# A change to a kernel

A Trainium2 kernel in raw Bass. Each change is traced through the code before it is run; then its result is given, and at the end why.

## The inputs

From the reference program:

~~~python
kernel_name = 'mk_seq_preln_d1_jaxref_r4_f01435'
_drawn_inputs = setup_inputs
def setup_inputs(seed: int=0):
    np.random.seed(seed)
    _w = jnp.asarray
    def _L0_attn_setup():
        import jax, jax.numpy as jnp
        import numpy as np
        BLOCK_H = 32
        BLOCK_W = 32
        N_FEAT = 1024
        K_FEAT = 1024
        key = jax.random.key(seed)
        k1, k2, k3 = jax.random.split(key, 3)
        data = jax.random.normal(k1, (4, 256, K_FEAT), dtype=jnp.float32)
        weight = jax.random.normal(k2, (N_FEAT, K_FEAT), dtype=jnp.float32) * 0.02
        nb, kb = (N_FEAT // BLOCK_H, K_FEAT // BLOCK_W)
        block_pattern = jax.random.randint(k3, (nb, kb), 0, 2, dtype=jnp.int32)
        mask = jnp.repeat(jnp.repeat(block_pattern, BLOCK_H, axis=0), BLOCK_W, axis=1)
        return {'data': data, 'weight': weight, 'mask': mask}
    _L0_attn_in = _L0_attn_setup()
    def _L0_ffn_setup():
        import jax, jax.numpy as jnp
        import numpy as np
        TOP_K = 2
        key = jax.random.key(seed)
        k0, k1, k2 = jax.random.split(key, 3)
        B, S, D, H, E = (4, 512, 1024, 1024, 8)
        sc = 1.0 / np.sqrt(D).astype(np.float32)
        x = jax.random.normal(k0, (B, S, D), dtype=jnp.float32)
        W_gate = jax.random.normal(k1, (D, E), dtype=jnp.float32) * sc
        b_gate = jnp.zeros((E,), dtype=jnp.float32)
        W_e = jax.random.normal(k2, (E, D, H), dtype=jnp.float32) * sc
        b_e = jnp.zeros((E, H), dtype=jnp.float32)
        return {'x': x, 'W_gate': W_gate, 'b_gate': b_gate, 'W_e': W_e, 'b_e': b_e}
    _L0_ffn_in = _L0_ffn_setup()
    _d = {'L0_attn_data': _L0_attn_in['data'], 'L0_attn_weight': _L0_attn_in['weight'], 'L0_attn_mask': _L0_attn_in['mask'], 'L0_ffn_W_gate': _L0_ffn_in['W_gate'], 'L0_ffn_b_gate': _L0_ffn_in['b_gate'], 'L0_ffn_W_e': _L0_ffn_in['W_e'], 'L0_ffn_b_e': _L0_ffn_in['b_e']}
    _x0 = _d['L0_attn_data']
    _d['L0_attn_data'] = jax.random.normal(jax.random.fold_in(jax.random.key(seed), 1), (4, 512, 1024), dtype=_x0.dtype)
    del _x0
    return _d
def setup_inputs(seed=0):
    import zlib
    import numpy as np
    out = dict(_drawn_inputs(seed))
    spreads = {'L0_ffn_b_gate': (0.0, 0.1), 'L0_ffn_b_e': (0.0, 0.1)}
    factors = {}
    for name, (base, spread) in spreads.items():
        noise = np.random.default_rng([zlib.crc32(name.encode()), seed]).standard_normal(out[name].shape)
        drawn = base * np.exp(spread * noise) if base else spread * noise
        out[name] = jnp.asarray(drawn.astype(out[name].dtype))
    for name, factor in factors.items():
        out[name] = (out[name] * factor).astype(out[name].dtype)
    return out
~~~

## The kernel

This version passes the check below. Parts that the changes do not touch are left out, as marked.

~~~python
from contextlib import ExitStack
import concourse.bass as bass
from concourse import mybir
F32 = mybir.dt.float32
F32R = mybir.dt.float32r
F16 = mybir.dt.float16
I32 = mybir.dt.int32
ALU = mybir.AluOpType
ACT = mybir.ActivationFunctionType
AX = mybir.AxisListType
P = 128
EPS = 1e-5
TOP_K = 2
HI, LO = 0, 1
GATHER, ADD = 0, 1
PASSES = [(HI, HI), (HI, LO), (LO, HI)]
class Chain:
    def __init__(self, sem, steps=1, base=0):
        self.sem, self.steps, self.base = sem, steps, base
    def done(self, instruction):
        instruction.then_inc(self.sem, 1)
    def wait(self, engine, block, step=None, alone=None):
        value = self.base + block * self.steps + (self.steps if step is None else step)
        if not isinstance(value, int) or value > 0:
            engine.wait_ge(self.sem, value)
            if alone is not None and not isinstance(value, int):
                engine.sem_inc(alone, 1)
class Landings:
    def __init__(self, sems):
        self.sems = sems
    def done(self, instruction, parity):
        instruction.then_inc(self.sems[parity], 16)
    def wait(self, engine, parity, half):
        value = 16 * half + 16
        if not isinstance(value, int) or value > 0:
            engine.wait_ge(self.sems[parity], value)
def pipeline(engine, stages, n):
    stages = [(s[0], s[1], s[2] if len(s) > 2 else 0) for s in stages]
    leads = [lead for _, lead, _ in stages]
    first, last = -max(leads), n - min(leads)
    start = -min(leads) + 2
    turns = (n - max(leads) - start) // 2
    def peeled(lo, hi):
        for i in range(lo, hi):
            for stage, lead, from_block in stages:
                b = i + lead
                if from_block <= b < n:
                    stage(b, b % 2, b // 2)
    if turns < 2:
        peeled(first, last)
        return
    peeled(first, start)
    with engine.Fori(0, turns) as j:
        for u in range(2):
            for stage, lead, _ in stages:
                base = start + u + lead
                stage(2 * j + base, base % 2, j + base // 2)
    peeled(start + 2 * turns, last)
def build(nc, data, weight, mask, w_gate, b_gate, w_e, b_e, out):
    N_TOK, D = data.shape
    N_EXP, _, H = w_e.shape
    KT = D // P
    NB = N_TOK // P
    HALF = 512
    NH = H // HALF
    NT = D // P
    SUB = 32
    NSUB = D // SUB
    JB = N_TOK // P
    NC = N_EXP * JB
    N_BLOCKS = (TOP_K * N_TOK + N_EXP * (P - 1)) // P
    assert D == 1024 and H == D and weight.shape == (D, D) and NC == P and N_EXP == 8
    HD = D // 2
    ctx = ExitStack()
    with ctx:
        x2_rows = nc.dram_tensor("x2_rows", (N_TOK, D), F32, kind="Internal").ap()
        split_bias = nc.dram_tensor("split_bias", (N_EXP, 2, H), F32, kind="Internal").ap()
        cursor = [(nc.sbuf_base + 63) // 64 * 64]
        def at(name, shape, dt, offset):
            return nc.alloc_sbuf_tensor_at(name, shape, dt, offset=offset)
        def sb(name, shape, dt):
            size = 1
            for s in shape[1:]:
                size *= s
            size *= 2 if dt == F16 else 4
            t = at(name, shape, dt, cursor[0])
            cursor[0] += (size + 31) // 32 * 32
            return t
# ... lines 89 to 92 left out
        mask_stage = at("mask_stage", [P, NT, D], I32, slot_base + NT * D * 4)
        wT = at("wT", [P, 2, KT, D], F32R, slot_base + slot_bytes)
        raw = sb("raw", [P, 2, H], F32)
        bias_slot = sb("bias_slot", [2, 2, H], F32R)
        xb = sb("xb", [P, 2, D], F32)
        xr_offset = cursor[0]
        xr = sb("xr", [P, 2, D], F32)
        xT = sb("xT", [P, 2, 2, KT, P], F32R)
        bias_hl = at("bias_hl", [N_EXP, 2, H], F32R, cursor[0])
        x2 = sb("x2", [P, 2, D], F32)
        bias_raw = at("bias_raw", [N_EXP, H], F32, cursor[0])
        x2T = sb("x2T", [P, KT, P], F32)
        ident = sb("ident", [P, P], F32)
        group = sb("group", [P, P], F32)
        msum = sb("msum", [P, NT, NSUB], F32)
        emask = sb("emask", [P, NT, NSUB], F32)
        tri = sb("tri", [P, P], F16)
        ones16 = sb("ones16", [P, P], F16)
        ones_bias = sb("ones_bias", [2, P], F32R)
        lane = sb("lane", [P, P], F16)
        lane_first = sb("lane_first", [P, JB], F32)
        tri_e = sb("tri_e", [P, N_EXP, N_EXP], F32)
# ... lines 115 to 139 left out
        end, cursor[0] = cursor[0], xr_offset
# ... lines 141 to 150 left out
        slot_of = sb("slot_of", [P, N_BLOCKS], I32)
        ready_of = sb("ready_of", [P, N_BLOCKS], I32)
        through = sb("through", [P, N_EXP], I32)
        assert cursor[0] <= xr_offset + 2 * D * 4 and end <= nc.sbuf_usable_end
        def ps(name, shape, dt=F32):
            return ctx.enter_context(nc.psum_tensor(name, shape, dt))
        psT = ps("psT", [P, 2, KT, P])
        psO = ps("psO", [P, NH, HALF])
        psG = ps("psG", [P, HALF])
        psN = ps("psN", [P, 2, N_EXP])
        psQ = psT[:, 1, 0, :]
        def sem(name):
            return ctx.enter_context(nc.semaphore(name))
        def chain(name, steps=1):
            return Chain(sem(name), steps)
        def landings(name):
            return Landings([sem(name + "_even"), sem(name + "_odd")])
        s_void = sem("s_void")
        s_const, s_vconst, s_small = sem("s_const"), chain("s_vconst"), sem("s_small")
        c_bsplit, s_bstore = chain("c_bsplit"), sem("s_bstore")
        s_w = [sem(f"s_w{r}") for r in range(NT)]
        s_m = [sem(f"s_m{r}") for r in range(NT)]
        l_x, l_xr, l_raw, l_raw0, l_bias = (landings(n) for n in ("l_x", "l_xr", "l_raw", "l_raw0", "l_bias"))
# ... lines 174 to 176 left out
        c_msum, c_em, c_wm, c_wlo = chain("c_msum"), chain("c_em"), chain("c_wm"), chain("c_wlo")
        c_group, c_wt, c_whi = chain("c_group"), chain("c_wt"), chain("c_whi")
        c_st1, c_ln1, c_t1, c_xhi, c_xlo = chain("c_st1", 3), chain("c_ln1"), chain("c_t1"), chain("c_xhi"), chain("c_xlo")
        c_mm, c_res, c_st2, c_ln2 = chain("c_mm", NH), chain("c_res", NH), chain("c_st2", 3), chain("c_ln2")
        c_rs = [chain("c_rs1", 2), chain("c_rs2", 2)]
        c_t2, c_x2T, c_gate = chain("c_t2"), chain("c_x2T"), chain("c_gate")
        c_top, c_pos, c_hot, c_ids, c_queue = chain("c_top", 9), chain("c_pos"), chain("c_hot", 8), chain("c_ids"), chain("c_queue")
        c_tab_d, c_tab_p = chain("c_tab_d"), chain("c_tab_p")
        c_hi0, c_lo0, c_split = chain("c_hi0"), chain("c_lo0"), chain("c_split", 2)
        c_turn, c_rhi, c_rlo, c_half = chain("c_turn"), chain("c_rhi", 2), chain("c_rlo"), Chain(sem("c_half"), NH, NH)
        c_tok = [chain("c_tok_gather"), chain("c_tok_add")]
        c_out = chain("c_out", NH)
        block = ctx.enter_context(nc.Block())
        NCONST = 18
        @block.sync
        def _(eng):
            def load_x(t, p, h):
                c_t1.wait(eng, t - 2)
                l_x.done(eng.dma_start(xb[:, p, :], data[bass.ds(t * P, P), :]), p)
            def load_residual(t, p, h):
                l_x1.wait(eng, p, h - 1)
                c_ln2.wait(eng, t - 2, alone=s_void)
                l_xr.done(eng.dma_start(xr[:, p, :], data[bass.ds(t * P, P), :]), p)
            def store_x1(t, p, h):
                c_res.wait(eng, t)
                l_x1.done(eng.dma_start(out[bass.ds(t * P, P), :], xr[:, p, :]), p)
            def store_x2(t, p, h):
                c_ln2.wait(eng, t)
                l_x2.done(eng.dma_start(x2_rows[bass.ds(t * P, P), :], x2[:, p, :]), p)
            def load_piece(t, p, h):
                c_lo0.wait(eng, t - 2, alone=s_void)
                l_raw0.done(eng.dma_start(raw[:, p, 0:HALF], w_e[0, bass.ds(h * P, P), p * HALF:(p + 1) * HALF]), p)
            def load_chunk(e, kt, q):
                c_split.wait(eng, KT + 2 * q + kt % 2 - 2)
                l_raw.done(eng.dma_start(raw[:, kt % 2, :], w_e[bass.ds(e, 1), kt * P:(kt + 1) * P, :]
                                         .rearrange("e p h -> p (e h)")), kt % 2)
            def load_bias(e, s):
                l_bias.done(eng.dma_start(bias_slot[:, s, :].bitcast(F32),
                                          split_bias[bass.ds(e, 1), :, :].rearrange("e a h -> (e a) h")), s)
            load_x(0, 0, 0)
            load_x(1, 1, 0)
            for r in range(NT):
                rows = slice(r * P, (r + 1) * P)
                eng.dma_start(mask_stage[:, r, :], mask[rows, :]).then_inc(s_m[r], 16)
                eng.dma_start(w_stage[:, r, :], weight[rows, :]).then_inc(s_w[r], 16)
            eng.wait_ge(s_const, NCONST)
            eng.dma_start(out[N_TOK:N_TOK + P, :], raw[:, 0, :]).then_inc(s_spare, 16)
            eng.wait_ge(s_spare, 16)
            c_bsplit.wait(eng, 1)
            eng.dma_start(split_bias, bias_hl[:, :, :].bitcast(F32)).then_inc(s_bstore, 16)
            pipeline(eng, [(load_residual, 0), (store_x1, -1), (load_piece, 0), (load_x, 3, 2), (store_x2, -1)], NB)
            eng.wait_ge(s_bstore, 16)
            load_bias(0, 0)
            for p in range(2):
                c_lo0.wait(eng, NB - 2 + p)
            for kt in range(KT):
                load_chunk(1, kt, kt // 2)
            load_bias(1, 1)
            with eng.Fori(1, N_EXP // 2) as g:
                for s in range(2):
                    for kt in range(KT):
                        load_chunk(2 * g + s, kt, KT * g + (s - 1) * KT // 2 + kt // 2)
                    load_bias(2 * g + s, s)
        @block.tensor
        def _(eng):
            def products(psum, p, moving, before_last=None):
                n = 0
                for a, b in PASSES:
                    for kt in range(KT):
                        last = eng.matmul(psum, xT[:, p, a, kt, :], moving(b, kt),
                                          start=(n == 0), stop=(n == len(PASSES) * KT - 1 and before_last is None))
                        n += 1
                if before_last is not None:
                    last = before_last()
                return last
            def group_sums(r):
                c_msum.wait(eng, r)
                c_em.wait(eng, r - 1)
                c_group.done(eng.matmul(psG[:, 0:NSUB], group[:], msum[:, r, :], start=True, stop=True))
            def transpose_w(r):
                c_wm.wait(eng, r)
                c_whi.wait(eng, r - 2)
                c_wlo.wait(eng, r - 2)
                for kt in range(KT):
                    last = eng.transpose(psT[:, r % 2, kt, :], w_stage[:, r, kt * P:(kt + 1) * P], ident[:])
                c_wt.done(last)
            def transpose_x(t, p, h):
                c_ln1.wait(eng, t)
                c_xlo.wait(eng, t - 1)
                for kt in range(KT):
                    last = eng.transpose(psT[:, 0, kt, :], xb[:, p, kt * P:(kt + 1) * P], ident[:])
                c_t1.done(last)
            def project_half(n):
                def project(t, p, h):
                    c_xlo.wait(eng, t)
                    c_res.wait(eng, t - 1, n + 1)
                    c_mm.done(products(psO[:, n, :], p, lambda part, kt: wT[:, part, kt, n * HALF:(n + 1) * HALF]))
                return project
            def transpose_x2(t, p, h):
                c_ln2.wait(eng, t)
                c_queue.wait(eng, t - 3)
                for kt in range(KT):
                    last = eng.transpose(psT[:, 1, kt, :], x2[:, p, kt * P:(kt + 1) * P], ident[:])
                c_t2.done(last)
            def gate(t, p, h):
                c_x2T.wait(eng, t)
                c_top.wait(eng, t - 1, 1)
                for kt in range(KT):
                    last = eng.matmul(psG[:, 0:N_EXP], x2T[:, kt, :], wg[:, kt, :], start=(kt == 0), stop=(kt == KT - 1))
                c_gate.done(last)
            def places(t, p, h):
                c_top.wait(eng, t)
                c_hot.wait(eng, t - 1, 2)
                eng.matmul(psN[:, 0, :], tri[:], chosen[:], start=True, stop=True)
                c_pos.done(eng.matmul(psN[:, 1, :], ones16[:], chosen[:], start=True, stop=True))
            def enqueue(t, p, h):
                c_hot.wait(eng, t)
                c_queue.wait(eng, t - 1)
                for e in range(N_EXP):
                    last = eng.matmul(psQ[:, e * JB:(e + 1) * JB], row_hot[:, e, :], blk_tok[:, e, :], start=True, stop=True)
                c_ids.done(last)
            eng.wait_ge(s_const, NCONST)
            transpose_x(0, 0, 0)
            group_sums(0)
            for r in range(NT):
                if r + 1 < NT:
                    group_sums(r + 1)
                if r == 0:
                    c_xlo.wait(eng, 0)
                if r == NT // 2:
                    c_wlo.wait(eng, r - 1)
                    project_half(0)(0, 0, 0)
                transpose_w(r)
            c_wlo.wait(eng, NT - 1)
            eng.wait_ge(s_small, 48)
            pipeline(eng, [(project_half(0), 0, 1), (transpose_x, 1, 1), (gate, -2), (places, -3), (enqueue, -4),
                           (project_half(1), 0), (transpose_x2, -1)], NB)
            c_tab_d.wait(eng, 0, 1)
            eng.transpose(psT[:, 0, 0, :], queue[:], ident[:])
            c_tab_p.done(eng.matmul(psG[:, 0:1], act_row[:].rearrange("p e j -> p (e j)"), ident[:, 0:1], start=True, stop=True))
            c_tab_d.wait(eng, 0, 3)
            c_tab_p.done(eng.matmul(psG[:, 16:17], tri[:], act_c16[:, 0:1], start=True, stop=True))
            c_tab_d.wait(eng, 0, 8)
            eng.matmul(psG[:, 64:64 + N_BLOCKS], queueT[:], pick[:], start=True, stop=True).then_inc(c_half.sem, NH)
            c_tab_p.done(eng.matmul(psG[:, 128:128 + N_BLOCKS + N_EXP], ones16[:], meta_in[:], start=True, stop=True))
            def transpose_rows(b, p, h):
                l_gather.wait(eng, p, h)
                c_rhi.wait(eng, b - 1)
                for kt in range(KT):
                    last = eng.transpose(psT[:, 0, kt, :], x2[:, p, kt * P:(kt + 1) * P], ident[:])
                c_turn.done(last)
            def expert(b, p, h):
                s = eng.value_load(slot_of[0:1, bass.ds(b, 1)], min_val=0, max_val=1)
                ready = eng.value_load(ready_of[0:1, bass.ds(b, 1)], min_val=2 * KT, max_val=2 * KT * N_EXP)
                c_rlo.wait(eng, b)
                eng.wait_ge(c_split.sem, ready)
                for n in range(NH):
                    cols = slice(n * HALF, (n + 1) * HALF)
                    c_out.wait(eng, b - 1, n + 1)
                    moving = lambda part, kt: slots[:, bass.ds(s, 1), part, kt, cols].rearrange("p a n -> p (a n)")
                    bias = lambda: eng.matmul(psO[:, n, :], ones_bias[:, :],
                                              bias_slot[:, bass.ds(s, 1), cols].rearrange("p a n -> p (a n)"),
                                              start=False, stop=True)
                    c_half.done(products(psO[:, n, :], p, moving, bias))
            c_tab_d.wait(eng, 0, 14)
            c_lo0.wait(eng, NB - 1)
            l_bias.wait(eng, 0, 0)
            pipeline(eng, [(transpose_rows, 1), (expert, 0)], N_BLOCKS)
        @block.scalar
        def _(eng):
            eng.dma_start(bias_raw[:], b_e).then_inc(s_small, 16)
            eng.dma_start(wg[:], w_gate.rearrange("(k p) e -> p k e", p=P)).then_inc(s_small, 16)
            eng.dma_start(bg[:], b_gate.partition_broadcast(P)).then_inc(s_small, 16)
            def x_hi(t, p, h):
                c_t1.wait(eng, t)
                c_mm.wait(eng, t - 2)
                c_xhi.done(eng.activation(xT[:, p, HI, :, :], psT[:, 0, :, :], ACT.Copy))
            def x2_columns(t, p, h):
                c_t2.wait(eng, t)
                c_gate.wait(eng, t - 1)
                c_x2T.done(eng.activation(x2T[:], psT[:, 1, :, :], ACT.Copy))
            def piece_hi(t, p, h):
                l_raw0.wait(eng, p, h)
                c_hi0.done(eng.activation(slots[:, 0, HI, bass.ds(h, 1), p * HALF:(p + 1) * HALF].rearrange("p a n -> p (a n)"),
                                          raw[:, p, 0:HALF], ACT.Copy))
            x_hi(0, 0, 0)
            for r in range(NT):
                c_wt.wait(eng, r)
                c_whi.done(eng.activation(wT[:, HI, :, r * P:(r + 1) * P], psT[:, r % 2, :, :], ACT.Copy))
            eng.wait_ge(s_bstore, 16)
            pipeline(eng, [(x_hi, 1, 1), (piece_hi, 0), (x2_columns, -1)], NB)
            def rows_hi(b, p, h):
                c_turn.wait(eng, b)
                c_half.wait(eng, b - 2)
                c_rhi.done(eng.activation(xT[:, p, HI, :, :], psT[:, 0, :, :], ACT.Copy))
                c_rlo.wait(eng, b - 1)
                c_rhi.done(eng.activation(x2T[:], psT[:, 0, :, :], ACT.Copy))
            def relu_half(b, p, h):
                l_add.wait(eng, p, h - 1)
                for n in range(NH):
                    c_half.wait(eng, b, n + 1)
                    c_out.done(eng.activation(xb[:, p, n * HALF:(n + 1) * HALF], psO[:, n, :], ACT.Relu, scale=1.0 / TOP_K))
            c_mm.wait(eng, NB - 1)
            pipeline(eng, [(rows_hi, 1), (relu_half, 0)], N_BLOCKS)
        @block.vector
        def _(eng):
            eng.wait_ge(s_const, NCONST)
            s_vconst.done(eng.tensor_copy(ones_bias[:], ones16[0:2, :]))
            s_vconst.done(eng.memset(count[:], 0.0))
            s_vconst.done(eng.memset(queue[:], 0.0))
            s_vconst.done(eng.tensor_reduce(eminus[:, 0:1], upto[:], AX.X, ALU.add))
            s_vconst.wait(eng, 3)
            s_vconst.done(eng.tensor_scalar(eminus[:, 1:2], eminus[:, 0:1], -1.0, 1.0, ALU.mult, ALU.add))
            def stats(c, src, which, t, p, landed):
                landed()
                c.wait(eng, t - 1)
                for g in range(2):
                    c.done(eng.bn_stats(st[:, which, g, :], src[:, g * HD:(g + 1) * HD]))
                c.wait(eng, t, 2, alone=s_void)
                c.done(eng.bn_aggr(mv[:, which, p, :], st[:, which, :, :].rearrange("p g s -> p (g s)")))
            def normalise(c, c_which, which, src, dst, t, p):
                c_which.wait(eng, t)
                c.done(eng.tensor_scalar(dst, src, mv[:, which, p, 0:1], rs[:, which, 1:2], ALU.subtract, ALU.mult))
            def norm1(t, p, h):
                normalise(c_ln1, c_rs[0], 0, xb[:, p, :], xb[:, p, :], t, p)
            def norm2(t, p, h):
                l_x2.wait(eng, p, h - 1)
                c_t2.wait(eng, t - 2)
                normalise(c_ln2, c_rs[1], 1, xr[:, p, :], x2[:, p, :], t, p)
            def stats1(t, p, h):
                def landed():
                    l_x.wait(eng, p, h)
                    c_ln1.wait(eng, t - 2)
                stats(c_st1, xb[:, p, :], 0, t, p, landed)
            def stats2(t, p, h):
                def landed():
                    c_res.wait(eng, t)
                    c_ln2.wait(eng, t - 2)
                stats(c_st2, xr[:, p, :], 1, t, p, landed)
            def x_lo(t, p, h):
                c_xhi.wait(eng, t)
                c_xlo.done(eng.tensor_tensor(xT[:, p, LO, :, :], psT[:, 0, :, :], xT[:, p, HI, :, :].bitcast(F32), ALU.subtract))
            def residual(t, p, h):
                l_xr.wait(eng, p, h)
                for n in range(NH):
                    c_mm.wait(eng, t, n + 1)
                    cols = slice(n * HALF, (n + 1) * HALF)
                    c_res.done(eng.tensor_tensor(xr[:, p, cols], xr[:, p, cols], psO[:, n, :], ALU.add))
            def top2(t, p, h):
                c_gate.wait(eng, t)
                c_pos.wait(eng, t - 1)
# ... lines 428 to 445 left out
                c_top.done(eng.tensor_scalar(tok[:], tok[:], float(P), None, ALU.add))
            def one_hots(t, p, h):
                c_pos.wait(eng, t)
                c_hot.wait(eng, t - 1)
# ... lines 450 to 463 left out
                c_hot.done(eng.tensor_tensor(blk_tok[:], blk_hot[:],
                                             chosen_tok[:, p, :].unsqueeze(2).to_broadcast([P, N_EXP, JB]), ALU.mult))
            def add_queue(t, p, h):
                c_ids.wait(eng, t)
                c_queue.wait(eng, t - 1)
                c_queue.done(eng.tensor_tensor(queue[:], queue[:], psQ, ALU.add))
            def split_chunk(e_slot, kt, q):
                l_raw.wait(eng, kt % 2, q)
                c = KT + 2 * q + kt % 2
                c_split.done(eng.tensor_copy(slots[:, e_slot, HI, kt, :], raw[:, kt % 2, :]))
                c_split.wait(eng, c, 1)
                c_split.done(eng.tensor_tensor(slots[:, e_slot, LO, kt, :], raw[:, kt % 2, :],
                                               slots[:, e_slot, HI, kt, :].bitcast(F32), ALU.subtract))
            def split_expert(e_slot, e_half, q0):
                for kt in range(KT):
                    if kt == KT - 1:
                        l_bias.wait(eng, e_slot, e_half)
                    split_chunk(e_slot, kt, q0 + kt // 2)
            for t in range(2):
                stats1(t, t, 0)
                norm1(t, t, 0)
            x_lo(0, 0, 0)
            def w_lo(r):
                c_whi.wait(eng, r)
                here = slice(r * P, (r + 1) * P)
                c_wlo.done(eng.tensor_tensor(wT[:, LO, :, here], psT[:, r % 2, :, :], wT[:, HI, :, here].bitcast(F32), ALU.subtract))
            for r in range(NT):
                eng.wait_ge(s_m[r], 16)
                c_msum.done(eng.tensor_reduce(msum[:, r, :], mask_stage[:, r, :].rearrange("p (g s) -> p g s", s=SUB),
                                              AX.X, ALU.add))
                c_group.wait(eng, r)
                c_em.done(eng.tensor_scalar(emask[:, r, :], psG[:, 0:NSUB], 0.0, None, ALU.is_gt))
                if r > 1:
                    w_lo(r - 2)
            eng.wait_ge(s_small, 48)
            c_bsplit.done(eng.tensor_copy(bias_hl[:, HI, :], bias_raw[:]))
            c_bsplit.wait(eng, 0)
            c_bsplit.done(eng.tensor_tensor(bias_hl[:, LO, :], bias_raw[:], bias_hl[:, HI, :].bitcast(F32), ALU.subtract))
            w_lo(NT - 2)
            w_lo(NT - 1)
            eng.wait_ge(s_bstore, 16)
            pipeline(eng, [(residual, -1), (stats2, -1), (stats1, 2, 2), (norm2, -1), (norm1, 2, 2), (x_lo, 1, 1),
                           (top2, -2), (one_hots, -3), (add_queue, -4)], NB)
            c_hot.wait(eng, NB - 1)
            c_queue.wait(eng, NB - 1)
            for p in range(2):
                l_x1.wait(eng, p, NB // 2 - 1)
            c_ln2.wait(eng, NB - 1)
            tab = c_tab_d
            tab.done(eng.tensor_tensor(act_row[:], count[:].unsqueeze(2).to_broadcast([P, N_EXP, JB]),
# ... lines 514 to 531 left out
            tab.done(eng.tensor_scalar(slot_of[:], e_of[:], 1, None, ALU.bitwise_and))
            tab.done(eng.tensor_scalar(ready_of[:], e_of[:], 1.0, float(2 * KT), ALU.add, ALU.mult))
            c_mm.wait(eng, NB - 1)
            split_expert(1, 0, 0)
            tab.wait(eng, 0, 14)
            with eng.Fori(1, N_EXP // 2) as g:
                for s in range(2):
                    used = eng.value_load(through[0:1, bass.ds(2 * g + s - 2, 1)], min_val=NH, max_val=NH * (N_BLOCKS + 1))
                    eng.wait_ge(c_half.sem, used)
                    split_expert(s, g, KT * g + (s - 1) * KT // 2)
        @block.gpsimd
        def _(eng):
            def const(instruction):
                instruction.then_inc(s_const, 1)
# ... lines 546 to 552 left out
            const(eng.memset(half_neg[:], -0.5))
            eng.memset(rs[:], 0.0).then_inc(c_split.sem, 2 * KT)
            const(eng.iota(lane[:], [[1, P]], base=0, channel_multiplier=0, allow_small_or_imprecise_dtypes=True))
            const(eng.iota(lane_first[:], [[P, JB]], base=0, channel_multiplier=0, allow_small_or_imprecise_dtypes=True))
# ... lines 557 to 571 left out
            const(eng.affine_select(out=g4, in_=g4, pattern=[[SUB, P // SUB], [0, SUB]], compare_op=ALU.is_ge, fill=0.0,
                                    base=SUB - 1, channel_multiplier=-1))
            def inverse_std(which, stats_done):
                c = c_rs[which]
                def run(t, p, h):
                    c.wait(eng, t - 1)
                    (c_ln1, c_ln2)[which].wait(eng, t - 1)
                    stats_done.wait(eng, t, alone=s_void)
                    c.done(eng.tensor_scalar(rs[:, which, 0:1], mv[:, which, p, 1:2], EPS, None, ALU.add))
                    c.wait(eng, t, 1)
                    c.done(eng.tensor_tensor(rs[:, which, 1:2], rs[:, which, 0:1], half_neg[:], ALU.pow))
                return run
            def piece_lo(t, p, h):
                c_hi0.wait(eng, t)
                cols = slice(p * HALF, (p + 1) * HALF)
                c_lo0.done(eng.tensor_tensor(slots[:, 0, LO, bass.ds(h, 1), cols].rearrange("p a n -> p (a n)"), raw[:, p, 0:HALF],
                                             slots[:, 0, HI, bass.ds(h, 1), cols].rearrange("p a n -> p (a n)").bitcast(F32), ALU.subtract))
            inverse_std(0, c_st1)(0, 0, 0)
            inverse_std(0, c_st1)(1, 1, 0)
            for r in range(NT):
                c_em.wait(eng, r)
                eng.wait_ge(s_w[r], 16)
                rows = w_stage[:, r, :].rearrange("p (g s) -> p g s", s=SUB)
                c_wm.done(eng.tensor_tensor(rows, rows, emask[:, r, :].unsqueeze(2).to_broadcast([P, NSUB, SUB]), ALU.mult))
            c_wt.wait(eng, NT - 1)
            pipeline(eng, [(inverse_std(1, c_st2), -1), (inverse_std(0, c_st1), 2, 2), (piece_lo, 0)], NB)
            def set_tokens(which, b, p):
                c_tok[which].done(eng.tensor_copy(tok_at[:, which, p:p + 1], tok_of[:, bass.ds(b, 1)]))
                c_tok[which].wait(eng, b, alone=s_void)
            def by_token(which, p):
                return bass.IndirectOffsetOnAxis(ap=tok_at[:, which, p:p + 1], axis=0)
            def gather_rows(b, p, h):
                c_turn.wait(eng, b - 2)
                set_tokens(GATHER, b, p)
                l_gather.done(eng.indirect_dma_start(x2[:, p, :], None, x2_rows, by_token(GATHER, p),
                                                     bounds_check=N_TOK - 1, oob_is_err=False), p)
            def rows_lo(b, p, h):
                c_rhi.wait(eng, b)
                c_rlo.done(eng.tensor_tensor(xT[:, p, LO, :, :], x2T[:], xT[:, p, HI, :, :].bitcast(F32), ALU.subtract))
            def add_rows(b, p, h):
                if isinstance(b, int):
                    if b > 0:
                        l_add.wait(eng, 1 - p, (b - 1) // 2)
                else:
                    l_add.wait(eng, 1 - p, h if p == 1 else h - 1)
                set_tokens(ADD, b, p)
                c_out.wait(eng, b, alone=s_void)
                l_add.done(eng.indirect_dma_start(out, by_token(ADD, p), xb[:, p, :], None, bounds_check=N_TOK + P - 1,
                                                  compute_op=ALU.add), p)
            for p in range(2):
                l_x1.wait(eng, p, NB // 2 - 1)
                l_x2.wait(eng, p, NB // 2 - 1)
            eng.wait_ge(s_spare, 16)
            c_tab_d.wait(eng, 0, 12)
            pipeline(eng, [(gather_rows, 2), (rows_lo, 1), (add_rows, 0)], N_BLOCKS)
            for p in range(2):
                l_add.wait(eng, p, (N_BLOCKS - 1 - p) // 2)
_INS = ["L0_attn_data", "L0_attn_weight", "L0_attn_mask", "L0_ffn_W_gate", "L0_ffn_b_gate", "L0_ffn_W_e", "L0_ffn_b_e"]
def kernel(**inputs):
# ... lines 631 to 634 left out
    B, S, D = inputs["L0_attn_data"].shape
    arrays, args = {}, []
    for name in _INS:
# ... lines 638 to 641 left out
        args.append(nc.dram_tensor(name, a.shape, mybir.dt.from_np(a.dtype), kind="ExternalInput").ap())
    args.append(nc.dram_tensor("rows_out", (B * S + P, D), F32, kind="ExternalOutput").ap())
# ... lines 644 to 647 left out
~~~

## The check

Each version is built for the chip and then run in the instruction-level simulator with its race detector on. The run must end, and the outputs must be finite and agree with the reference within bounds. A version can fail by a data race, a semaphore race, a deadlock, NaN or inf, wrong values, a read of memory that it has not written, or a refusal by the build. The simulator fills memory that was never written with NaN and refuses most reads of bytes that still belong to an earlier tile.

## Change 1, to the kernel above

~~~diff
--- before.py
+++ after.py
@@ -74,7 +74,6 @@
     ctx = ExitStack()
     with ctx:
         x2_rows = nc.dram_tensor("x2_rows", (N_TOK, D), F32, kind="Internal").ap()
-        split_bias = nc.dram_tensor("split_bias", (N_EXP, 2, H), F32, kind="Internal").ap()
         cursor = [(nc.sbuf_base + 63) // 64 * 64]
         def at(name, shape, dt, offset):
             return nc.alloc_sbuf_tensor_at(name, shape, dt, offset=offset)
@@ -93,14 +92,12 @@
         mask_stage = at("mask_stage", [P, NT, D], I32, slot_base + NT * D * 4)
         wT = at("wT", [P, 2, KT, D], F32R, slot_base + slot_bytes)
         raw = sb("raw", [P, 2, H], F32)
-        bias_slot = sb("bias_slot", [2, 2, H], F32R)
+        bias_slot = sb("bias_slot", [P, 2, H], F32)
         xb = sb("xb", [P, 2, D], F32)
         xr_offset = cursor[0]
         xr = sb("xr", [P, 2, D], F32)
         xT = sb("xT", [P, 2, 2, KT, P], F32R)
-        bias_hl = at("bias_hl", [N_EXP, 2, H], F32R, cursor[0])
         x2 = sb("x2", [P, 2, D], F32)
-        bias_raw = at("bias_raw", [N_EXP, H], F32, cursor[0])
         x2T = sb("x2T", [P, KT, P], F32)
         ident = sb("ident", [P, P], F32)
         group = sb("group", [P, P], F32)
@@ -108,7 +105,6 @@
         emask = sb("emask", [P, NT, NSUB], F32)
         tri = sb("tri", [P, P], F16)
         ones16 = sb("ones16", [P, P], F16)
-        ones_bias = sb("ones_bias", [2, P], F32R)
         lane = sb("lane", [P, P], F16)
         lane_first = sb("lane_first", [P, JB], F32)
         tri_e = sb("tri_e", [P, N_EXP, N_EXP], F32)
@@ -159,6 +155,7 @@
         psG = ps("psG", [P, HALF])
         psN = ps("psN", [P, 2, N_EXP])
         psQ = psT[:, 1, 0, :]
+        psX = psO[:, :, :].rearrange("p n (k q) -> p (n k) q", q=P)
         def sem(name):
             return ctx.enter_context(nc.semaphore(name))
         def chain(name, steps=1):
@@ -167,7 +164,6 @@
             return Landings([sem(name + "_even"), sem(name + "_odd")])
         s_void = sem("s_void")
         s_const, s_vconst, s_small = sem("s_const"), chain("s_vconst"), sem("s_small")
-        c_bsplit, s_bstore = chain("c_bsplit"), sem("s_bstore")
         s_w = [sem(f"s_w{r}") for r in range(NT)]
         s_m = [sem(f"s_m{r}") for r in range(NT)]
         l_x, l_xr, l_raw, l_raw0, l_bias = (landings(n) for n in ("l_x", "l_xr", "l_raw", "l_raw0", "l_bias"))
@@ -185,7 +181,7 @@
         c_hi0, c_lo0, c_split = chain("c_hi0"), chain("c_lo0"), chain("c_split", 2)
         c_turn, c_rhi, c_rlo, c_half = chain("c_turn"), chain("c_rhi", 2), chain("c_rlo"), Chain(sem("c_half"), NH, NH)
         c_tok = [chain("c_tok_gather"), chain("c_tok_add")]
-        c_out = chain("c_out", NH)
+        c_out, c_seed = chain("c_out", NH), chain("c_seed", NH)
         block = ctx.enter_context(nc.Block())
         NCONST = 18
         @block.sync
@@ -211,21 +207,20 @@
                 l_raw.done(eng.dma_start(raw[:, kt % 2, :], w_e[bass.ds(e, 1), kt * P:(kt + 1) * P, :]
                                          .rearrange("e p h -> p (e h)")), kt % 2)
             def load_bias(e, s):
-                l_bias.done(eng.dma_start(bias_slot[:, s, :].bitcast(F32),
-                                          split_bias[bass.ds(e, 1), :, :].rearrange("e a h -> (e a) h")), s)
-            load_x(0, 0, 0)
-            load_x(1, 1, 0)
+                l_bias.done(eng.dma_start(bias_slot[:, s, :], b_e[bass.ds(e, 1), :].rearrange("e h -> (e h)")
+                                          .partition_broadcast(P)), s)
             for r in range(NT):
                 rows = slice(r * P, (r + 1) * P)
+                if r == 1:
+                    load_x(0, 0, 0)
+                if r == NT // 2:
+                    load_x(1, 1, 0)
                 eng.dma_start(mask_stage[:, r, :], mask[rows, :]).then_inc(s_m[r], 16)
                 eng.dma_start(w_stage[:, r, :], weight[rows, :]).then_inc(s_w[r], 16)
             eng.wait_ge(s_const, NCONST)
             eng.dma_start(out[N_TOK:N_TOK + P, :], raw[:, 0, :]).then_inc(s_spare, 16)
             eng.wait_ge(s_spare, 16)
-            c_bsplit.wait(eng, 1)
-            eng.dma_start(split_bias, bias_hl[:, :, :].bitcast(F32)).then_inc(s_bstore, 16)
             pipeline(eng, [(load_residual, 0), (store_x1, -1), (load_piece, 0), (load_x, 3, 2), (store_x2, -1)], NB)
-            eng.wait_ge(s_bstore, 16)
             load_bias(0, 0)
             for p in range(2):
                 c_lo0.wait(eng, NB - 2 + p)
@@ -239,15 +234,15 @@
                     load_bias(2 * g + s, s)
         @block.tensor
         def _(eng):
-            def products(psum, p, moving, before_last=None):
-                n = 0
-                for a, b in PASSES:
-                    for kt in range(KT):
-                        last = eng.matmul(psum, xT[:, p, a, kt, :], moving(b, kt),
-                                          start=(n == 0), stop=(n == len(PASSES) * KT - 1 and before_last is None))
-                        n += 1
-                if before_last is not None:
-                    last = before_last()
+            def one_pass(i, psum, p, moving, seeded=False):
+                a, b = PASSES[i]
+                for kt in range(KT):
+                    last = eng.matmul(psum, xT[:, p, a, kt, :], moving(b, kt), start=(i == 0 and kt == 0 and not seeded),
+                                      stop=(i == len(PASSES) - 1 and kt == KT - 1), skip_group_check=seeded)
+                return last
+            def products(*args):
+                for i in range(len(PASSES)):
+                    last = one_pass(i, *args)
                 return last
             def group_sums(r):
                 c_msum.wait(eng, r)
@@ -263,14 +258,17 @@
             def transpose_x(t, p, h):
                 c_ln1.wait(eng, t)
                 c_xlo.wait(eng, t - 1)
+                into = psX if isinstance(t, int) and t == 0 else psT[:, 0, :, :]
                 for kt in range(KT):
-                    last = eng.transpose(psT[:, 0, kt, :], xb[:, p, kt * P:(kt + 1) * P], ident[:])
+                    last = eng.transpose(into[:, kt, :], xb[:, p, kt * P:(kt + 1) * P], ident[:])
                 c_t1.done(last)
+            def w_half(n):
+                return lambda part, kt: wT[:, part, kt, n * HALF:(n + 1) * HALF]
             def project_half(n):
                 def project(t, p, h):
                     c_xlo.wait(eng, t)
                     c_res.wait(eng, t - 1, n + 1)
-                    c_mm.done(products(psO[:, n, :], p, lambda part, kt: wT[:, part, kt, n * HALF:(n + 1) * HALF]))
+                    c_mm.done(products(psO[:, n, :], p, w_half(n)))
                 return project
             def transpose_x2(t, p, h):
                 c_ln2.wait(eng, t)
@@ -292,24 +290,29 @@
             def enqueue(t, p, h):
                 c_hot.wait(eng, t)
                 c_queue.wait(eng, t - 1)
+                c_x2T.wait(eng, min(t + 2, NB - 1) if isinstance(t, int) else t + 2)
                 for e in range(N_EXP):
                     last = eng.matmul(psQ[:, e * JB:(e + 1) * JB], row_hot[:, e, :], blk_tok[:, e, :], start=True, stop=True)
                 c_ids.done(last)
             eng.wait_ge(s_const, NCONST)
-            transpose_x(0, 0, 0)
             group_sums(0)
             for r in range(NT):
                 if r + 1 < NT:
                     group_sums(r + 1)
+                transpose_w(r)
                 if r == 0:
+                    transpose_x(0, 0, 0)
+                i = r - NT // 2
+                if i == 0:
+                    c_wlo.wait(eng, r - 1)
                     c_xlo.wait(eng, 0)
-                if r == NT // 2:
-                    c_wlo.wait(eng, r - 1)
-                    project_half(0)(0, 0, 0)
-                transpose_w(r)
+                if 0 <= i < len(PASSES):
+                    last = one_pass(i, psO[:, 0, :], 0, w_half(0))
+                    if i == len(PASSES) - 1:
+                        c_mm.done(last)
             c_wlo.wait(eng, NT - 1)
-            eng.wait_ge(s_small, 48)
-            pipeline(eng, [(project_half(0), 0, 1), (transpose_x, 1, 1), (gate, -2), (places, -3), (enqueue, -4),
+            eng.wait_ge(s_small, 32)
+            pipeline(eng, [(project_half(0), 0, 1), (transpose_x, 1, 1), (enqueue, -4), (places, -3), (gate, -2),
                            (project_half(1), 0), (transpose_x2, -1)], NB)
             c_tab_d.wait(eng, 0, 1)
             eng.transpose(psT[:, 0, 0, :], queue[:], ident[:])
@@ -322,6 +325,8 @@
             def transpose_rows(b, p, h):
                 l_gather.wait(eng, p, h)
                 c_rhi.wait(eng, b - 1)
+                if isinstance(b, int) and b == 1:
+                    c_rlo.wait(eng, 0)
                 for kt in range(KT):
                     last = eng.transpose(psT[:, 0, kt, :], x2[:, p, kt * P:(kt + 1) * P], ident[:])
                 c_turn.done(last)
@@ -332,25 +337,21 @@
                 eng.wait_ge(c_split.sem, ready)
                 for n in range(NH):
                     cols = slice(n * HALF, (n + 1) * HALF)
-                    c_out.wait(eng, b - 1, n + 1)
+                    c_seed.wait(eng, b, n + 1)
                     moving = lambda part, kt: slots[:, bass.ds(s, 1), part, kt, cols].rearrange("p a n -> p (a n)")
-                    bias = lambda: eng.matmul(psO[:, n, :], ones_bias[:, :],
-                                              bias_slot[:, bass.ds(s, 1), cols].rearrange("p a n -> p (a n)"),
-                                              start=False, stop=True)
-                    c_half.done(products(psO[:, n, :], p, moving, bias))
+                    c_half.done(products(psO[:, n, :], p, moving, True))
             c_tab_d.wait(eng, 0, 14)
             c_lo0.wait(eng, NB - 1)
-            l_bias.wait(eng, 0, 0)
             pipeline(eng, [(transpose_rows, 1), (expert, 0)], N_BLOCKS)
         @block.scalar
         def _(eng):
-            eng.dma_start(bias_raw[:], b_e).then_inc(s_small, 16)
             eng.dma_start(wg[:], w_gate.rearrange("(k p) e -> p k e", p=P)).then_inc(s_small, 16)
             eng.dma_start(bg[:], b_gate.partition_broadcast(P)).then_inc(s_small, 16)
             def x_hi(t, p, h):
                 c_t1.wait(eng, t)
                 c_mm.wait(eng, t - 2)
-                c_xhi.done(eng.activation(xT[:, p, HI, :, :], psT[:, 0, :, :], ACT.Copy))
+                source = psX if isinstance(t, int) and t == 0 else psT[:, 0, :, :]
+                c_xhi.done(eng.activation(xT[:, p, HI, :, :], source, ACT.Copy))
             def x2_columns(t, p, h):
                 c_t2.wait(eng, t)
                 c_gate.wait(eng, t - 1)
@@ -359,11 +360,11 @@
                 l_raw0.wait(eng, p, h)
                 c_hi0.done(eng.activation(slots[:, 0, HI, bass.ds(h, 1), p * HALF:(p + 1) * HALF].rearrange("p a n -> p (a n)"),
                                           raw[:, p, 0:HALF], ACT.Copy))
-            x_hi(0, 0, 0)
             for r in range(NT):
                 c_wt.wait(eng, r)
                 c_whi.done(eng.activation(wT[:, HI, :, r * P:(r + 1) * P], psT[:, r % 2, :, :], ACT.Copy))
-            eng.wait_ge(s_bstore, 16)
+                if r == 0:
+                    x_hi(0, 0, 0)
             pipeline(eng, [(x_hi, 1, 1), (piece_hi, 0), (x2_columns, -1)], NB)
             def rows_hi(b, p, h):
                 c_turn.wait(eng, b)
@@ -371,21 +372,41 @@
                 c_rhi.done(eng.activation(xT[:, p, HI, :, :], psT[:, 0, :, :], ACT.Copy))
                 c_rlo.wait(eng, b - 1)
                 c_rhi.done(eng.activation(x2T[:], psT[:, 0, :, :], ACT.Copy))
-            def relu_half(b, p, h):
+            def seed_half(b, slot, n):
+                cols = slice(n * HALF, (n + 1) * HALF)
+                c_out.wait(eng, b - 1, n + 1)
+                c_seed.done(eng.activation(psO[:, n, :], bias_slot[:, bass.ds(slot, 1), cols].rearrange("p a n -> p (a n)"),
+                                           ACT.Copy))
+            def biases_of(b):
+                slot = eng.value_load(slot_of[0:1, bass.ds(b, 1)], min_val=0, max_val=1)
+                ready = eng.value_load(ready_of[0:1, bass.ds(b, 1)], min_val=2 * KT, max_val=2 * KT * N_EXP)
+                eng.wait_ge(c_split.sem, ready)
+                return slot
+            def relu_and_seed(b, p, h):
                 l_add.wait(eng, p, h - 1)
+                last = isinstance(b, int) and b == N_BLOCKS - 1
                 for n in range(NH):
                     c_half.wait(eng, b, n + 1)
                     c_out.done(eng.activation(xb[:, p, n * HALF:(n + 1) * HALF], psO[:, n, :], ACT.Relu, scale=1.0 / TOP_K))
+                    if not last:
+                        if n == 0:
+                            slot = biases_of(b + 1)
+                        seed_half(b + 1, slot, n)
             c_mm.wait(eng, NB - 1)
-            pipeline(eng, [(rows_hi, 1), (relu_half, 0)], N_BLOCKS)
+            c_res.wait(eng, NB - 1)
+            c_tab_d.wait(eng, 0, 14)
+            l_bias.wait(eng, 0, 0)
+            slot = biases_of(0)
+            for n in range(NH):
+                seed_half(0, slot, n)
+            pipeline(eng, [(rows_hi, 1), (relu_and_seed, 0)], N_BLOCKS)
         @block.vector
         def _(eng):
             eng.wait_ge(s_const, NCONST)
-            s_vconst.done(eng.tensor_copy(ones_bias[:], ones16[0:2, :]))
             s_vconst.done(eng.memset(count[:], 0.0))
             s_vconst.done(eng.memset(queue[:], 0.0))
             s_vconst.done(eng.tensor_reduce(eminus[:, 0:1], upto[:], AX.X, ALU.add))
-            s_vconst.wait(eng, 3)
+            s_vconst.wait(eng, 2)
             s_vconst.done(eng.tensor_scalar(eminus[:, 1:2], eminus[:, 0:1], -1.0, 1.0, ALU.mult, ALU.add))
             def stats(c, src, which, t, p, landed):
                 landed()
@@ -415,7 +436,8 @@
                 stats(c_st2, xr[:, p, :], 1, t, p, landed)
             def x_lo(t, p, h):
                 c_xhi.wait(eng, t)
-                c_xlo.done(eng.tensor_tensor(xT[:, p, LO, :, :], psT[:, 0, :, :], xT[:, p, HI, :, :].bitcast(F32), ALU.subtract))
+                source = psX if isinstance(t, int) and t == 0 else psT[:, 0, :, :]
+                c_xlo.done(eng.tensor_tensor(xT[:, p, LO, :, :], source, xT[:, p, HI, :, :].bitcast(F32), ALU.subtract))
             def residual(t, p, h):
                 l_xr.wait(eng, p, h)
                 for n in range(NH):
@@ -474,36 +496,39 @@
                 c_split.wait(eng, c, 1)
                 c_split.done(eng.tensor_tensor(slots[:, e_slot, LO, kt, :], raw[:, kt % 2, :],
                                                slots[:, e_slot, HI, kt, :].bitcast(F32), ALU.subtract))
-            def split_expert(e_slot, e_half, q0):
-                for kt in range(KT):
+            def split_expert(e_slot, e_half, q0, from_chunk=0):
+                for kt in range(from_chunk, KT):
                     if kt == KT - 1:
                         l_bias.wait(eng, e_slot, e_half)
                     split_chunk(e_slot, kt, q0 + kt // 2)
-            for t in range(2):
-                stats1(t, t, 0)
-                norm1(t, t, 0)
-            x_lo(0, 0, 0)
+            def sum_mask(r):
+                eng.wait_ge(s_m[r], 16)
+                c_msum.done(eng.tensor_reduce(msum[:, r, :], mask_stage[:, r, :].rearrange("p (g s) -> p g s", s=SUB),
+                                              AX.X, ALU.add))
             def w_lo(r):
                 c_whi.wait(eng, r)
                 here = slice(r * P, (r + 1) * P)
                 c_wlo.done(eng.tensor_tensor(wT[:, LO, :, here], psT[:, r % 2, :, :], wT[:, HI, :, here].bitcast(F32), ALU.subtract))
+            sum_mask(0)
             for r in range(NT):
-                eng.wait_ge(s_m[r], 16)
-                c_msum.done(eng.tensor_reduce(msum[:, r, :], mask_stage[:, r, :].rearrange("p (g s) -> p g s", s=SUB),
-                                              AX.X, ALU.add))
+                for t in range(2):
+                    if r == t * NT // 2:
+                        stats1(t, t, 0)
+                if r + 1 < NT:
+                    sum_mask(r + 1)
                 c_group.wait(eng, r)
                 c_em.done(eng.tensor_scalar(emask[:, r, :], psG[:, 0:NSUB], 0.0, None, ALU.is_gt))
+                for t in range(2):
+                    if r == t * NT // 2:
+                        norm1(t, t, 0)
                 if r > 1:
                     w_lo(r - 2)
-            eng.wait_ge(s_small, 48)
-            c_bsplit.done(eng.tensor_copy(bias_hl[:, HI, :], bias_raw[:]))
-            c_bsplit.wait(eng, 0)
-            c_bsplit.done(eng.tensor_tensor(bias_hl[:, LO, :], bias_raw[:], bias_hl[:, HI, :].bitcast(F32), ALU.subtract))
+                if r == 1:
+                    x_lo(0, 0, 0)
             w_lo(NT - 2)
             w_lo(NT - 1)
-            eng.wait_ge(s_bstore, 16)
             pipeline(eng, [(residual, -1), (stats2, -1), (stats1, 2, 2), (norm2, -1), (norm1, 2, 2), (x_lo, 1, 1),
-                           (top2, -2), (one_hots, -3), (add_queue, -4)], NB)
+                           (add_queue, -4), (one_hots, -3), (top2, -2)], NB)
             c_hot.wait(eng, NB - 1)
             c_queue.wait(eng, NB - 1)
             for p in range(2):
@@ -532,7 +557,11 @@
             tab.done(eng.tensor_scalar(slot_of[:], e_of[:], 1, None, ALU.bitwise_and))
             tab.done(eng.tensor_scalar(ready_of[:], e_of[:], 1.0, float(2 * KT), ALU.add, ALU.mult))
             c_mm.wait(eng, NB - 1)
-            split_expert(1, 0, 0)
+            for kt in range(2):
+                split_chunk(1, kt, 0)
+            c_rhi.wait(eng, 0, 1)
+            c_rlo.done(eng.tensor_tensor(xT[:, 0, LO, :, :], psT[:, 0, :, :], xT[:, 0, HI, :, :].bitcast(F32), ALU.subtract))
+            split_expert(1, 0, 0, 2)
             tab.wait(eng, 0, 14)
             with eng.Fori(1, N_EXP // 2) as g:
                 for s in range(2):
@@ -586,9 +615,10 @@
                 cols = slice(p * HALF, (p + 1) * HALF)
                 c_lo0.done(eng.tensor_tensor(slots[:, 0, LO, bass.ds(h, 1), cols].rearrange("p a n -> p (a n)"), raw[:, p, 0:HALF],
                                              slots[:, 0, HI, bass.ds(h, 1), cols].rearrange("p a n -> p (a n)").bitcast(F32), ALU.subtract))
-            inverse_std(0, c_st1)(0, 0, 0)
-            inverse_std(0, c_st1)(1, 1, 0)
             for r in range(NT):
+                for t in range(2):
+                    if r == t * NT // 2:
+                        inverse_std(0, c_st1)(t, t, 0)
                 c_em.wait(eng, r)
                 eng.wait_ge(s_w[r], 16)
                 rows = w_stage[:, r, :].rearrange("p (g s) -> p g s", s=SUB)
@@ -623,7 +653,7 @@
                 l_x2.wait(eng, p, NB // 2 - 1)
             eng.wait_ge(s_spare, 16)
             c_tab_d.wait(eng, 0, 12)
-            pipeline(eng, [(gather_rows, 2), (rows_lo, 1), (add_rows, 0)], N_BLOCKS)
+            pipeline(eng, [(gather_rows, 2), (rows_lo, 1, 1), (add_rows, 0)], N_BLOCKS)
             for p in range(2):
                 l_add.wait(eng, p, (N_BLOCKS - 1 - p) // 2)
 _INS = ["L0_attn_data", "L0_attn_weight", "L0_attn_mask", "L0_ffn_W_gate", "L0_ffn_b_gate", "L0_ffn_W_e", "L0_ffn_b_e"]
~~~

### Trace

1. The hunks, in order.
 - `split_bias`, `bias_hl`, `bias_raw`, `ones_bias`, `c_bsplit` and `s_bstore` go. `bias_slot` becomes `[P, 2, H]` F32.
 - `psX` is a view of psO (two banks). `c_seed` (NH steps) is new.
 - Sync: `load_bias` broadcasts a row of `b_e`. The x loads move to r=1 and r=4, and the bias store goes.
 - Tensor: `one_pass` replaces the loop. Tile 0 transposes into psX. Projection 0 is spread over r=4,5,6. `enqueue` waits on `c_x2T` and moves ahead of `places` and `gate`. `s_small` is 32. Experts accumulate onto a seed.
 - Scalar: x_hi(0) moves, the `s_bstore` wait goes, and `relu_and_seed` is new.
 - Vector: startup is reordered, the last three stages are reversed, and it computes lo rows of block 0.
 - GpSimd: startup is moved, and `rows_lo` starts at block 1.

2. Space and shapes. `bias_slot` took 2*1024*4 = 8192 bytes per partition before and takes the same now; `ones_bias` frees 512. psO strides are 512 for n and 128 for k, so `(n k)` merges to stride 128 and each transpose stays in one bank. The bias activation writes 512 F32 to PSUM from SBUF, which is legal for ScalarE.

3. Constants. `s_vconst` had four increments before `wait(eng, 3)` (value 4); now three before `wait(eng, 2)` (value 3). Scalar issues two small DMAs, giving 32. Does Vector still see `bg` landed? Tensor waits `s_small` 32 before any `gate`, and `top2` waits `c_gate`, so yes.

4. Removed `s_bstore` waits. `piece_hi` writes slot 0 HI, and `piece_lo` writes slot 0 LO, where `mask_stage` lies. Scalar has passed `c_wt` for all r, so the weight transposes are finished. GpSimd has passed `c_em.wait(eng, 7)`, and em(7) follows c_group(7), which follows c_msum(7). The staging reads are closed. No bias tile aliases x2 any more.

5. Startup, r=0. Vector: sum_mask(0), stats1(0), sum_mask(1), group 0, em(0), norm1(0). GpSimd runs inverse_std(0) after c_st1, then waits em(0). Tensor: group_sums(0), group_sums(1) (needs msum(1), em(0)), transpose_w(0), transpose_x(0) (needs ln1(0)). Scalar: whi(0), then x_hi(0). At r=1 Vector takes group 1, issued in Tensor's r=0, then x_lo(0). No cycle.

6. Startup, r=4. stats1(1) needs x(1), issued by sync before mask 4. GpSimd's inverse_std(1) precedes its `c_em.wait(eng, 4)`; norm1(1) follows. Tensor waits c_wlo(3), which Vector makes at its r=5. That trip needs c_group(5), issued in Tensor's r=4 before the wait. At r=7 only the ordinary transpose remains; `c_wlo.wait(eng, NT - 1)` protects psT before the pipeline.

7. Partial projection. wT columns 0:512 are rows r=0..3, covered by c_wlo(3). `c_xlo.wait(eng, 0)` closes psX reads before the start flag of pass 0. Intervening transposes and group sums hit other banks, so the bits of psO bank 0 survive passes 1 and 2.

8. Enqueue. At turn i, `enqueue(i-4)` waits c_x2T(i-2). transpose_x2(i-2) was issued in turn i-1, and x2_columns(i-2) needs gate(i-3), also turn i-1. For t=0 it waits tile 2; in the loop t reaches 9 (tile 11); for t=14 and 15 the min gives 15. transpose_x2(i-1) waits c_queue(i-4), so psQ is read before overwriting. No deadlock or bank overlap.

9. Vector order. one_hots(i-3) needs places(i-3), which needs top2(i-3) from turn i-1. top2(i-2) needs gate(i-2), now after places, with c_pos(i-3) closing reads of `chosen`. The bodies of `one_hots` and `top2` are partly left out; printed waits are consistent.

10. Seeded accumulation. The Trainium skill's PSUM page states that ScalarE writes neither set nor clear has_written, and that a seed is kept only where the bit is set. Are the bits set? The last TensorE writes to each psO bank are the tile-15 projection over all 128 partitions and 512 columns, leaving every bit set. Seeded passes never use start=True. Every block therefore adds to its seed. `c_mm` and `c_res` at NB-1 precede the first seed.

11. Seed ordering. Block 0 waits l_bias(0,0). Later experts wait c_split for `ready`, which follows Vector's l_bias wait before chunk 7. Reuse: load_bias(e) follows load_chunk kt=7, whose wait implies chunk 5 split, hence c_half through expert e-2. Those matmuls waited c_seed, so bias reads are over.

12. Does Scalar deadlock by waiting for expert splits before relu half 1? For block b+1 Vector needs only the c_half of experts two earlier, all in blocks up to b. Half 1 of block b already has its seed, so Tensor completes c_half(b) without that relu. The last block, 38, skips seeding. It closes.

13. c_rlo has two producers. Vector makes value 1. GpSimd's rows_lo(1) needs c_rhi 4, whose last increment follows Scalar's `c_rlo.wait(eng, b - 1)` with b=1, value 1. The increments are ordered. Vector splits two chunks first; c_split begins at 16 and their loads need 14 and 16, so they proceed. transpose_rows(1) waits c_rlo(0), closing the PSUM overwrite.

14. Block 0's psT reads. Vector waits `c_rhi.wait(eng, 0, 1)`, then reads psT[:, 0]. Scalar's second copy to x2T reads the same banks, and its c_rlo wait for b-1=-1 is value 0, so it is skipped. The two reads are unordered. No bytes are written, so no value dependence is broken; but the PSUM page says concurrent reads by different engines in one bank collide too. The other examined PSUM handovers are ordered. Whether the check flags read against read is not shown, so this stays a real risk.

15. Weighing: startup, seeds, slot reuse and semaphore order close. The riskiest new access for data is the seed under start=False, closed by the bits of the last projection and `c_seed.wait(eng, b, n + 1)`. The one open point is the read-read overlap of step 14, which would appear as B. With no conflicting write found, a pass is somewhat more likely.

Verdict before the run: it passes the check (chance of passing: 62 in 100).

### Result

The version failed with a data race.

~~~text
PsumBankConflict: PSUM bank conflict (core 0): DVE READ(psT) and the earlier Activation READ(psT) both use PSUM bank 0, partitions 0-31, and nothing orders them: the earlier instruction is Activation instruction #62 and engine DVE is only synchronized with Activation instructions through #61.
Prior Instruction I-3276 : ACT Activation out=[dt.float32@x2T_59_set:[[1024, 128], [1, 1024]]] in=[dt.float32@psT_set:[[2048, 128], [1, 1024]], 0, 1, 0] func=ActivationFunctionType.Copy  update:S[c_rhi]++1
Current Instruction I-4394 : DVE TensorTensor wait:S[c_rhi]>=1 out=[dt.float32r@xT_57_set+1024:[[4096, 128], [1, 1024]]] in=[dt.float32@psT_set:[[2048, 128], [1, 1024]], dt.float32@xT_57_set:[[4096, 128], [1, 1024]]] op=AluOpType.subtract  update:S[c_rlo]++1
~~~

## Trying a fix

Step 14 found this. The DVE read waits only for `S[c_rhi]>=1`, the first copy of `rows_hi(0)`; Activation #62 is the second, into `x2T`, while DVE is synchronized through #61. Both read psT bank 0. The repair must count the second copy.

~~~diff
--- before.py
+++ after.py
@@ -560,5 +560,5 @@
             for kt in range(2):
                 split_chunk(1, kt, 0)
-            c_rhi.wait(eng, 0, 1)
+            c_rhi.wait(eng, 0)
             c_rlo.done(eng.tensor_tensor(xT[:, 0, LO, :, :], psT[:, 0, :, :], xT[:, 0, HI, :, :].bitcast(F32), ALU.subtract))
             split_expert(1, 0, 0, 2)
~~~

`c_rhi` has two steps, so the wait becomes 2 and both Scalar reads precede the Vector read. The second copy of block 0 has no effective wait, so no cycle arises. Later increments stay ordered after the two counted, and `transpose_rows(1)` still waits for `c_rlo`. The remaining risk is a second fault in the expert phase, notably the seeded accumulation, which the stopped run may not have reached. The traced ordering there holds, so a pass is likely. Chance of passing: 85 in 100.

The patched version passed the check.

The run confirms that waiting for both Scalar reads ends the conflict and that no second fault appears in this check; the patched version was not run on a chip. The patch cures the fault. It gives up the overlap of Vector's subtraction with Scalar's second copy. It also keeps block 0's copy to `x2T`, which nothing reads since `rows_lo` starts at block 1; dropping it in `rows_hi` would be another place to mend, and would need its increment of `c_rhi` made up, because the later waits count two per block.

## Why change 1 failed

The deciding rule, from the Trainium skill's PSUM page, is that two engines may not use one bank and quadrant at once, reads against reads included. Before the change `rows_lo` read `x2T`, not PSUM, and waited for both copies of its block. On a chip the harm is real if the reads overlap: the page reports `PSUM_COLLISION` and mostly wrong data for colliding readers. Whether they overlap here is not run.

The trace in hindsight. Step 14 found the exact pair, then stopped short. It wrote "No bytes are written, so no value dependence is broken", treating the case as doubtful, and "Whether the check flags read against read is not shown". The check's description names a data race but says nothing of two reads; the PSUM page the trace cited, however, counts ScalarE read against VectorE read as a collision that returns wrong data. Nothing in the code ordered the pair, whatever the timing. Step 15 should therefore have ranked it as the likely failure and forecast a data race; the absence of a "conflicting write" was no reason to lean to a pass.

Counts that hold on recount are those of step 13, where `c_split` begins at 16 with loads needing 14 and 16, of step 8, where `enqueue` reaches tile 9 in the loop, and of step 12, where the last block is 38.

To carry over. When a second engine starts reading a PSUM bank directly, see that the read is ordered, before or after, against every access that another engine makes to the same bank and quadrant, not just against the one whose result it needs. Check which guarding waits vanish at block 0.
